# A change to a kernel

A Trainium2 kernel in Tile for eight cores. Each change is traced through the code before it is run; then its result is given, and at the end why.

## The inputs

From the reference program:

~~~python
kernel_name = 'mk_seq_preln_d1_jaxref_r4_5cbb7b'
_drawn_inputs = setup_float32
def setup_float32(seed: int=0):
    np.random.seed(seed)
    _w = jnp.asarray
    def _L0_attn_setup():
        import jax, jax.numpy as jnp
        import numpy as np
        B, S, E = (2, 1024, 256)
        H = 16
        W = 64
        def _chunk3(x):
            prev = jnp.pad(x[:, :-1], ((0, 0), (1, 0), (0, 0), (0, 0), (0, 0)))
            nxt = jnp.pad(x[:, 1:], ((0, 0), (0, 1), (0, 0), (0, 0), (0, 0)))
            return jnp.stack([prev, x, nxt], axis=-1)
        key = jax.random.key(0)
        ks = jax.random.split(key, 4)
        hs = jax.random.normal(ks[0], (B, S, E), jnp.float32)
        def lin(k):
            kw, kb = jax.random.split(k)
            return (jax.random.normal(kw, (E, E), jnp.float32) * 0.02, jax.random.normal(kb, (E,), jnp.float32) * 0.02)
        Wq, bq = lin(ks[1])
        Wk, bk = lin(ks[2])
        Wv, bv = lin(ks[3])
        return {'hidden_states': hs, 'Wq': Wq, 'bq': bq, 'Wk': Wk, 'bk': bk, 'Wv': Wv, 'bv': bv}
    _L0_attn_in = _L0_attn_setup()
    def _L0_ffn_setup():
        import jax, jax.numpy as jnp
        import numpy as np
        D = 256
        H = 1024
        E = 8
        TOPK = 2
        CAP_F = 1.25
        key = jax.random.key(0)
        ks = jax.random.split(key, 6)
        sc = 0.02
        return {'x': jax.random.normal(ks[0], (4, 512, D), jnp.float32), 'Wg': jax.random.normal(ks[1], (D, E), jnp.float32) * sc, 'bg': jnp.zeros((E,), jnp.float32), 'W1': jax.random.normal(ks[2], (E, D, H), jnp.float32) * sc, 'W2': jax.random.normal(ks[3], (E, D, H), jnp.float32) * sc, 'W3': jax.random.normal(ks[4], (E, H, D), jnp.float32) * sc}
    _L0_ffn_in = _L0_ffn_setup()
    _d = {'L0_attn_hidden_states': _L0_attn_in['hidden_states'], 'L0_attn_Wq': _L0_attn_in['Wq'], 'L0_attn_bq': _L0_attn_in['bq'], 'L0_attn_Wk': _L0_attn_in['Wk'], 'L0_attn_bk': _L0_attn_in['bk'], 'L0_attn_Wv': _L0_attn_in['Wv'], 'L0_attn_bv': _L0_attn_in['bv'], 'L0_ffn_Wg': _L0_ffn_in['Wg'], 'L0_ffn_bg': _L0_ffn_in['bg'], 'L0_ffn_W1': _L0_ffn_in['W1'], 'L0_ffn_W2': _L0_ffn_in['W2'], 'L0_ffn_W3': _L0_ffn_in['W3']}
    _x0 = _d['L0_attn_hidden_states']
    _d['L0_attn_hidden_states'] = jax.random.normal(jax.random.fold_in(jax.random.key(0), 1), (32, 512, 256), dtype=_x0.dtype)
    del _x0
    return _d
def setup_float32(seed=0):
    import zlib
    import numpy as np
    out = dict(_drawn_inputs(seed))
    spreads = {'L0_ffn_bg': (0.0, 0.749)}
    factors = {'L0_attn_Wq': 8.0,
     'L0_attn_bq': 8.0,
     'L0_attn_Wk': 8.0,
     'L0_attn_bk': 200.0,
     'L0_attn_bv': 2.787,
     'L0_ffn_Wg': 3.457,
     'L0_ffn_W1': 3.033,
     'L0_ffn_W2': 3.0,
     'L0_ffn_W3': 2.999}
    for name, (base, spread) in spreads.items():
        noise = np.random.default_rng([zlib.crc32(name.encode()), seed]).standard_normal(out[name].shape)
        drawn = base * np.exp(spread * noise) if base else spread * noise
        out[name] = jnp.asarray(drawn.astype(out[name].dtype))
    for name, factor in factors.items():
        out[name] = (out[name] * factor).astype(out[name].dtype)
    return out
def setup_inputs():
    return {k: jnp.asarray(v).astype(jnp.bfloat16) for k, v in setup_float32(0).items()}
~~~

## The kernel

This version passes the check below. Parts that the changes do not touch are left out, as marked.

~~~python
from contextlib import ExitStack
from itertools import chain
import concourse.bass as bass
import concourse.tile as tile
from concourse import mybir
from concourse.libnrt import PhysicalAddress, logical_to_physical_core_id
from concourse.masks import make_identity
from concourse.replica_groups import get_dma_mask_from_physical
from concourse.kernels.custom_comms.mesh import (
    tile_mesh_alltoall_device,
)
BF = mybir.dt.bfloat16
F16 = mybir.dt.float16
F32 = mybir.dt.float32
I32 = mybir.dt.int32
U32 = mybir.dt.uint32
ALU = mybir.AluOpType
ACTF = mybir.ActivationFunctionType
AX = mybir.AxisListType
NSTEP = 4
NE = 8
CAP = 2560
EPS = 1e-5
T1 = 2
PHASES = ((0, 1), (1, T1))
NPASS = -(-(18 - 1 - T1) // T1)
HALF = 1024
VS = 4096
RW = 304
BIG = 65536.0
DEN_LO = 1e-20
DEN_HI = 1e30
REDO = 32
GROUPS = [list(range(8))]
def input_shard_spec():
    return {}
def bc(ap, shape):
    return ap.to_broadcast(shape)
class K:
    def __init__(self, tc, ins, outs):
        self.tc = tc
        self.nc = tc.nc
        self.ins = ins
        self.out = outs[0]
    def consts(self, pool, psum):
        nc, ins = self.nc, self.ins
        self.ident = pool.tile([128, 128], F16, name="ident")
        make_identity(nc, self.ident[:])
        self.identb = identb = pool.tile([128, 128], BF, name="identb")
        make_identity(nc, identb[:])
        ones = pool.tile([128, 128], F16, name="ones")
        nc.vector.memset(ones[:], 1.0)
        self.ones = ones
        self.c128 = pool.tile([128, 128], F16, name="c128")
        nc.vector.memset(self.c128[:], 1.0 / 128)
        def mask(name, pattern, base, cm, op):
            m = pool.tile([128, 128], F16, name=name)
            nc.gpsimd.affine_select(m[:], ones[:], pattern, op, 0.0, base=base, channel_multiplier=cm)
            return m
        self.tri_incl = mask("tri_incl", [[1, 128]], 0, -1, ALU.is_ge)
        tri_strict = mask("tri_strict", [[1, 128]], 0, -1, ALU.is_gt)
        lt16 = mask("lt16", [[16, 8], [0, 16]], -1, -1, ALU.is_ge)
        le16b = pool.tile([128, 128], F16, name="le16b")
        nc.gpsimd.affine_select(
            le16b[:], ones[:], [[16, 8], [0, 16]], ALU.is_ge, 0.0, base=15, channel_multiplier=-1
        )
        self.m_lt = lt16
        self.m_le = le16b
        self.m_eq = pool.tile([128, 128], F16, name="m_eq")
        nc.vector.tensor_copy(self.m_eq[:], tri_strict[:])
        self.m_all0 = pool.tile([128, 128], F16, name="m_all0")
        p0 = pool.tile([128, 1], F32, name="p0")
        self.p0 = p0
        pi = pool.tile([128, 1], I32, name="pi")
        nc.gpsimd.iota(pi[:], [[0, 1]], base=0, channel_multiplier=1)
        pb = pool.tile([128, 1], I32, name="pb")
        nc.vector.tensor_single_scalar(pb[:], pi[:], 15, ALU.bitwise_and)
        nc.vector.tensor_single_scalar(p0[:], pb[:], 0.0, ALU.is_equal)
        nc.vector.tensor_scalar(self.m_all0[:], ones[:], p0[:], None, ALU.mult)
        self.m_pre = pool.tile([128, 128], F16, name="m_pre")
        nc.vector.tensor_scalar(self.m_pre[:], lt16[:], p0[:], None, ALU.mult)
        po = pool.tile([128, 1], I32, name="po")
        nc.vector.tensor_single_scalar(po[:], pi[:], 16, ALU.bitwise_and)
        modd = pool.tile([128, 1], F32, name="modd")
        nc.vector.tensor_single_scalar(modd[:], po[:], 0.0, ALU.not_equal)
        meven = pool.tile([128, 1], F32, name="meven")
        nc.vector.tensor_single_scalar(meven[:], po[:], 0.0, ALU.is_equal)
        self.modd, self.meven = modd, meven
        self.iota8 = pool.tile([128, 8], U32, name="iota8")
        nc.gpsimd.iota(self.iota8[:], [[1, 8]], base=0, channel_multiplier=0)
        nc.vector.tensor_single_scalar(self.base_loc[:], self.iota8[:], float(VS), ALU.mult)
        self.floor1 = pool.tile([128, 8], F32, name="floor1")
        nc.vector.tensor_single_scalar(self.floor1[:], self.base_loc[:], 128.0, ALU.add)
        i128 = pool.tile([128, 128], I32, name="i128")
        nc.gpsimd.iota(i128[:], [[1, 128]], base=0, channel_multiplier=0)
        self.iota128 = pool.tile([128, 128], F16, name="iota128")
        nc.vector.tensor_copy(self.iota128[:], i128[:])
        ih = pool.tile([128, 8, 3], I32, name="ih")
        nc.gpsimd.iota(ih[:], [[VS // 128, 8], [1, 3]], base=0, channel_multiplier=0)
        self.hlist = pool.tile([128, 24], F16, name="hlist")
        self.hlist0 = pool.tile([128, 24], F16, name="hlist0")
        nc.gpsimd.tensor_copy(self.hlist0[:], ih[:].rearrange("p a b -> p (a b)"))
        nc.gpsimd.tensor_copy(self.hlist[:], self.hlist0[:])
        ni = pool.tile([128, 16], I32, name="ni")
        nc.gpsimd.iota(ni[:], [[512, 4], [16, 4]], base=0, channel_multiplier=1)
        p48 = pool.tile([128, 1], I32, name="p48")
        nc.vector.tensor_single_scalar(p48[:], pi[:], 4, ALU.arith_shift_right)
        p48f = pool.tile([128, 1], F32, name="p48f")
        nc.vector.tensor_single_scalar(p48f[:], p48[:], 48.0, ALU.mult)
        self.nidx = pool.tile([128, 16], F32, name="nidx")
        nc.vector.tensor_scalar(self.nidx[:], ni[:], p48f[:], None, ALU.add)
        self.trash = [pool.tile([128, 1], F32, name=f"trash{ph}") for ph in range(2)]
        for ph in range(2):
            nc.vector.tensor_single_scalar(self.trash[ph][:], pi[:], float(HALF * (ph + 1)), ALU.add)
        self.mhalf = pool.tile([128, 4], F32, name="mhalf")
        nc.gpsimd.memset(self.mhalf[:], -0.5)
        cnt = pool.tile([128, 2], I32, name="cnt")
        nc.gpsimd.iota(cnt[:, 0:1], [[0, 1]], base=0, channel_multiplier=1)
        nc.gpsimd.iota(cnt[:, 1:2], [[0, 1]], base=127, channel_multiplier=-1)
        cf = pool.tile([128, 2], F32, name="cf")
        nc.vector.tensor_copy(cf[:], cnt[:])
        ge1 = pool.tile([128, 2], F32, name="ge1")
        nc.vector.tensor_single_scalar(ge1[:], cf[:], 63.5, ALU.is_lt)
        z1 = pool.tile([128, 2], F32, name="z1")
        nc.vector.tensor_single_scalar(z1[:], cf[:], 0.5, ALU.is_gt)
        nc.vector.tensor_mul(ge1[:], ge1[:], z1[:])
        nc.vector.tensor_mul(cf[:], cf[:], ge1[:])
# ... lines 128 to 130 left out
        for i, nm in enumerate(["Wq", "Wk", "Wv"]):
            w = pool.tile([128, 2, 256], BF, name="wld", bufs=2)
            nc.scalar.dma_start(w[:], ins["L0_attn_" + nm][:, :].rearrange("(t p) d -> p t d", p=128))
            ps = psum.tile([128, 2, 256], BF, name="tp", tag="tp")
            for t in range(2):
                for k in range(2):
                    nc.tensor.transpose(
                        ps[:, k, t * 128:(t + 1) * 128], w[:, t, k * 128:(k + 1) * 128], identb[:]
                    )
            o = pool.tile([128, 2, 256], BF, name="wT" + nm)
            if i == 0:
                nc.vector.tensor_single_scalar(o[:], ps[:], 0.25, ALU.mult)
            else:
                nc.vector.tensor_copy(o[:], ps[:])
            wT.append(o)
        self.WqT, self.WkT, self.WvT = wT
        bq16 = pool.tile([128, 2], BF, name="bq16")
# ... lines 148 to 150 left out
        self.bq = pool.tile([128, 2], F32, name="bq")
        nc.vector.tensor_single_scalar(self.bq[:], bq16[:], 0.25, ALU.mult)
        bk16 = pool.tile([128, 2], BF, name="bk16")
# ... lines 154 to 156 left out
        bk32 = pool.tile([128, 2], F32, name="bk32")
        nc.vector.tensor_single_scalar(bk32[:], bk16[:], -1.0, ALU.mult)
        hm = pool.tile([128, 8], F32, name="hm")
        nc.gpsimd.memset(hm[:], 1.0)
        hm2 = pool.tile([128, 8], F32, name="hm2")
        nc.gpsimd.affine_select(hm2[:], hm[:], [[-16, 8]], ALU.is_ge, 0.0, base=0, channel_multiplier=1)
        hm3 = pool.tile([128, 8], F32, name="hm3")
        nc.gpsimd.affine_select(hm3[:], hm2[:], [[16, 8]], ALU.is_ge, 0.0, base=15, channel_multiplier=-1)
        self.BKn = pool.tile([128, 2, 8], F16, name="BKn")
        for g in range(2):
            nc.vector.tensor_scalar(self.BKn[:, g, :], hm3[:], bk32[:, g:g + 1], None, ALU.mult)
        self.bv = pool.tile([128, 256], BF, name="bv")
        nc.scalar.dma_start(self.bv[:], ins["L0_attn_bv"][:].unsqueeze(0).to_broadcast([128, 256]))
        self.bg = pool.tile([128, 8], BF, name="bg")
        nc.scalar.dma_start(self.bg[:], ins["L0_ffn_bg"][:].unsqueeze(0).to_broadcast([128, 8]))
        self.Wg = pool.tile([128, 2, 8], BF, name="Wg")
        nc.scalar.dma_start(self.Wg[:], ins["L0_ffn_Wg"][:, :].rearrange("(k p) e -> p k e", p=128))
    def load_weights(self, pool, es):
        nc, ins = self.nc, self.ins
        for e in es:
            w1 = pool.tile([128, 2, 1024], BF, name=f"W1_{e}", bufs=1)
            nc.sync.dma_start(w1[:], ins["L0_ffn_W1"][e].rearrange("(k p) h -> p k h", p=128))
            w2 = pool.tile([128, 2, 1024], BF, name=f"W2_{e}", bufs=1)
            nc.sync.dma_start(w2[:], ins["L0_ffn_W2"][e].rearrange("(k p) h -> p k h", p=128))
            w3 = pool.tile([128, 8, 256], BF, name=f"W3_{e}", bufs=1)
            nc.sync.dma_start(w3[:], ins["L0_ffn_W3"][e].rearrange("(k p) d -> p k d", p=128))
            self.W1.append(w1)
            self.W2.append(w2)
            self.W3.append(w3)
    def rstd(self, pool, mv, tag):
        nc = self.nc
        ve = pool.tile([128, 4], F32, name="ve", tag=tag + "ve")
        nc.vector.tensor_single_scalar(ve[:], mv[:, :, 1], EPS, ALU.add)
        r = pool.tile([128, 4], F32, name="rs", tag=tag + "rs")
        nc.gpsimd.tensor_tensor(r[:], ve[:], self.mhalf[:], ALU.pow)
        nb = pool.tile([128, 4], F32, name="nb", tag=tag + "nb")
        nc.gpsimd.tensor_tensor(nb[:], mv[:, :, 0], r[:], ALU.mult)
        nc.gpsimd.tensor_scalar(nb[:], nb[:], -1.0, None, ALU.mult)
        return ve, r, nb
    def load_x(self, j):
        nc = self.nc
        x = self.ins["L0_attn_hidden_states"]
        xt = self.apool.tile([128, 4, 256], BF, name=f"xt{j}", bufs=1)
        nc.sync.dma_start(
            xt[:], x[bass.ds(self.pid + 8 * j, 1), :, :].rearrange("b (t p) d -> p (b t) d", p=128)
        )
        self.xt.append(xt)
    def norm1(self, j):
        nc, pool = self.nc, self.apool
        xt = self.xt[j]
        st = pool.tile([128, 4, 6], F32, name="st")
        mv = pool.tile([128, 4, 2], F32, name="mv")
# ... lines 209 to 217 left out
        xh = pool.tile([128, 4, 256], F16, name=f"xh{j % 3}", bufs=1)
        self.xh.append(xh)
        for t in range(4):
            nc.gpsimd.tensor_scalar(
                xh[:, t, :], xt[:, t, :], rs[:, t:t + 1], nb[:, t:t + 1], ALU.mult, ALU.add
            )
        yield
        yield
    def front(self, j, safe=False):
# ... lines 227 to 229 left out
        xT = pool.tile([128, 2, 576], F16, name="xT", bufs=1)
# ... lines 231 to 235 left out
        QT = pool.tile([128, 2, 512], F16, name="QT")
        Kb = pool.tile([128, 2, 8, 2, 64], F16, name="Kb")
# ... lines 238 to 240 left out
        for g in range(2):
            pss = []
            for W in (self.WqT, self.WkT):
                ps = self.pp.tile([128, 512], F32, name="pj", tag="pj")
                for k in range(2):
                    nc.tensor.matmul(
                        ps[:], W[:, k, g * 128:(g + 1) * 128], xT[:, k, 0:512], start=(k == 0), stop=(k == 1)
                    )
                pss.append(ps)
            yield
            Kr = pool.tile([128, 512], F16, name="Kr")
            nc.scalar.copy(Kr[:], pss[1][:])
            nc.vector.tensor_scalar(QT[:, g, :], pss[0][:], self.bq[:, g:g + 1], None, ALU.add)
            for par, m in ((0, self.meven), (1, self.modd)):
                nc.vector.tensor_scalar(
# ... lines 256 to 258 left out
        for w2 in range(2):
            pss = []
            for w in (2 * w2, 2 * w2 + 1):
                sh = w // 2
                ps = self.pp.tile([128, 2, 256], F32, name="pj", tag="pj")
                for ci in range(2):
                    c = 4 * (w % 2) + 2 * ci + sh
                    for k in range(2):
                        nc.tensor.matmul(
                            ps[:, ci, :], xT[:, k, c * 64:c * 64 + 128], self.WvT[:, k, :],
                            start=(k == 0), stop=False,
                        )
                    nc.tensor.matmul(ps[:, ci, :], self.c128[:], self.bv[:], start=False, stop=True)
                pss.append(ps)
            yield
            for w, ps in zip((2 * w2, 2 * w2 + 1), pss):
                sh = w // 2
                for par in range(2):
# ... lines 277 to 280 left out
                    if c < 6:
                        copy(Vb[lo:lo + 64, c:c + 3:2, :, par * 17:par * 17 + 16], src)
                    else:
                        for ci in range(2):
                            copy(Vb[lo:lo + 64, (c + 2 * ci) % 8, :, par * 17:par * 17 + 16], src[:, ci])
            yield
        ps = self.pp.tile([128, 2, 16], F32, name="pj", tag="pj")
        for mi, m in ((0, 0), (1, 3)):
            for g in range(2):
                nc.tensor.matmul(
                    ps[:, mi, g * 8:(g + 1) * 8], QT[:, g, m * 128:(m + 1) * 128], self.BKn[:, g, :],
                    start=True, stop=True,
                )
        yield
        if safe:
            nc.vector.tensor_copy(pad[:], ps[:])
        else:
            nc.scalar.activation(pad[:], ps[:], ACTF.Exp)
        yield
    def scores(self, j, g, k):
        nc = self.nc
        xt, QT, Kb, Vb, pad = self.fr[j]
        P = self.P[g]
        lo = 128 if k == 0 else 64
        hi = 384 if k == 3 else 448
        tiles = [self.psS.tile([128, 2, 512], F32, name=f"S{h}", tag=f"S{h}") for h in range(2)]
        for h in range(2):
            for ci in range(2):
                c = 2 * k + ci
                q0 = max(0, c - 1) * 64
                q1 = min(8, c + 2) * 64
                base = 64 if ci == 0 else 256
                if c == 0:
                    base = 128
                for r in (2 * h, 2 * h + 1):
                    nc.tensor.matmul(
                        tiles[h][:, r % 2, base:base + (q1 - q0)],
                        Kb[r * 32:(r + 1) * 32, g, c, :, :],
# ... lines 319 to 323 left out
    def pv(self, j, g, m):
        nc, pool = self.nc, self.apool
        xt, QT, Kb, Vb, pad = self.fr[j]
        P = self.P[g]
        if g == 0 and m == 0:
            self.at.append(pool.tile([128, 4, 256], F32, name="at"))
            self.dn.append(pool.tile([128, 64], F32, name="dn"))
        po = self.po.tile([128, 136], F32, name="po", tag="po")
        for r in range(4):
# ... lines 333 to 337 left out
            for i, (l, c) in enumerate(srcs):
                nc.tensor.matmul(
                    po[:, r * 34:(r + 1) * 34], l, Vb[:, c, g * 4 + r, :], start=(i == 0), stop=(i == len(srcs) - 1)
                )
        self.evac = (j, g, m, po)
    def finish_pv(self):
# ... lines 344 to 351 left out
        if m in (0, 3):
            den = pool.tile([128, 8], F32, name="den")
            nc.vector.scalar_tensor_tensor(
                den[:], pad[:, m // 3, g * 8:(g + 1) * 8], self.npad[:, m // 3:m // 3 + 1], pov[:, :, 16],
                ALU.mult, ALU.add,
            )
            nc.vector.reciprocal(rec, den[:])
        else:
            nc.vector.reciprocal(rec, pov[:, :, 16])
        nc.vector.tensor_tensor(
            at[:, m, g * 128:(g + 1) * 128].rearrange("p (h d) -> p h d", d=16),
            pov[:, :, 0:16],
            rec.unsqueeze(2).to_broadcast([128, 8, 16]),
            ALU.mult,
        )
# ... lines 367 to 382 left out
            def run(gens):
                return [p for p in gens if next(p, 0) is None]
# ... lines 385 to 413 left out
    def gather_ffn0(self):
        nc, pool = self.nc, self.apool
        self.xr0 = [
            pool.tile([128, 4, 256], F16, name=f"xr0{h}", tag=f"xh{1 + h}", bufs=1) for h in range(2)
        ]
        for e in range(NE - 1):
            nc.gpsimd.indirect_dma_start(
                self.xr0[e // 4][:, e % 4, :], None, self.xin[0][:, :],
                bass.IndirectOffsetOnAxis(ap=self.idx[0][0][:, e:e + 1], axis=0),
            )
            yield
    def ffn0(self):
# ... lines 426 to 428 left out
        y4 = pool.tile([128, 4, 256], BF, name="y4", tag="xT", bufs=1)
        def T(e):
            ps = self.pp.tile([128, 2, 128], F16, name="ftp0", tag="pj")
            for k in range(2):
                nc.tensor.transpose(ps[:, k, :], xr[e // 4][:, e % 4, k * 128:(k + 1) * 128], self.ident[:])
            yield
            XT[e] = pool.tile([128, 2, 128], F16, name="XT0", tag="Kr")
            nc.vector.tensor_copy(XT[e][:], ps[:])
        def A(e, u, h):
            ps = self.psS.tile([128, 2, 4, 128], F32, name=f"ab{u}", tag=f"S{u}")
            for i, W in enumerate((self.W1[e], self.W2[e])):
                for v in range(4):
                    hh = u * 4 + v
                    for k in range(2):
                        nc.tensor.matmul(
                            ps[:, i, v, :], W[:, k, hh * 128:(hh + 1) * 128], XT[e][:, k, :],
                            start=(k == 0), stop=(k == 1),
                        )
            sl = pool.tile([128, 4, 128], F32, name="sl0", tag="QT")
# ... lines 448 to 450 left out
        def W(e, h):
            py = self.pp.tile([128, 256], F32, name="py0", tag="pj")
            for hh in range(8):
                nc.tensor.matmul(py[:], h[:, hh, :], self.W3[e][:, hh, :], start=(hh == 0), stop=(hh == 7))
            yield
            nc.scalar.activation(y4[:, e % 4, :], py[:], ACTF.Copy, scale=inf[:, 1, e:e + 1])
            yield
            nc.gpsimd.indirect_dma_start(
                self.yy[0][:, :], bass.IndirectOffsetOnAxis(ap=didx[:, e:e + 1], axis=0),
                y4[:, e % 4, :], None, compute_op=ALU.add,
            )
        hs = [None] * NE
        def seq():
            yield [T(0)]
            for e in range(NE - 1):
                hs[e] = pool.tile([128, 8, 128], BF, name="h0", tag="Kb")
                yield [A(e, 0, hs[e])]
                if e + 1 < NE - 1:
                    yield [T(e + 1), A(e, 1, hs[e])]
                else:
                    yield [A(e, 1, hs[e])]
                if e:
                    yield [W(e - 1, hs[e - 1])]
            yield [W(NE - 2, hs[NE - 2])]
        live = []
        for new in seq():
            live = [g for g in live if next(g, 0) is None]
            for g in new:
# ... lines 479 to 485 left out
    def transposes(self, src, pool, tag):
        nc = self.nc
        ps = pool.tile([128, 2, 512], F16, name="tp", tag=tag)
        for t in range(4):
            for k in range(2):
                nc.tensor.transpose(
                    ps[:, k, t * 128:(t + 1) * 128], src[:, t, k * 128:(k + 1) * 128], self.ident[:]
                )
        return ps
    def post(self, j):
        nc, pool = self.nc, self.apool
        last = j == NSTEP - 1
        xt, x1, dn = self.xt[j], self.at[j], self.dn[j]
        st = pool.tile([128, 4, 6], F32, name="st2")
        mv = pool.tile([128, 4, 2], F32, name="mv2")
        lag = 1 if last else 2
        for t in range(4 + lag):
            if t >= lag:
# ... lines 504 to 506 left out
            if t < 4:
                (nc.vector if last else nc.gpsimd).tensor_tensor(x1[:, t, :], x1[:, t, :], xt[:, t, :], ALU.add)
            if t < 3 + lag:
                yield
        ve, rs, nb = self.rstd(pool, mv, "b")
        snd = pool.tile([128, 4, RW], F16, name="snd")
        for t in range(4):
            if last and t >= 2:
                nc.scalar.activation(
                    snd[:, t, 0:256], x1[:, t, :], ACTF.Identity, bias=nb[:, t:t + 1], scale=rs[:, t:t + 1]
                )
            else:
                (nc.vector if last else nc.gpsimd).tensor_scalar(
                    snd[:, t, 0:256], x1[:, t, :], rs[:, t:t + 1], nb[:, t:t + 1], ALU.mult, ALU.add
                )
        for _ in range((5, 3, 3, 1)[j]):
            yield
        xT = pool.tile([128, 2, 512], F16, name="x2T", bufs=1)
# ... lines 525 to 528 left out
        yield
        if last:
            nc.scalar.copy(xT[:, 0, :], tp[:, 0, :])
            nc.vector.tensor_copy(xT[:, 1, :], tp[:, 1, :])
        else:
            nc.vector.tensor_copy(xT[:], tp[:])
        gd = pool.tile([128, 2, 64], F32, name="gd")
        bad = pool.tile([128, 1], F32, name="bad")
        nc.vector.tensor_single_scalar(gd[:, 0, :], dn[:], 1.0 / DEN_HI, ALU.is_ge)
        nc.vector.scalar_tensor_tensor(gd[:, 1, :], dn[:], 1.0 / DEN_LO, gd[:, 0, :], ALU.is_le, ALU.mult)
        nc.vector.tensor_reduce(bad[:], gd[:, 1, :], AX.X, ALU.min)
        nc.vector.tensor_scalar(
            snd[:, :, 264:265], bad[:].unsqueeze(1).to_broadcast([128, 4, 1]), -1.0, 1.0, ALU.mult, ALU.add
        )
        yield
        pg = self.po.tile([128, 4, 8], F32, name="pg", tag="po")
        for t in range(4):
            for k in range(2):
                nc.tensor.matmul(
                    pg[:, t, :], xT[:, k, t * 128:(t + 1) * 128], self.Wg[:, k, :], start=(k == 0), stop=(k == 1)
                )
        yield
        lg = pool.tile([128, 4, 8], F32, name="lg")
        nc.vector.tensor_tensor(lg[:], pg[:], self.bg[:].unsqueeze(1).to_broadcast([128, 4, 8]), ALU.add)
        mx = pool.tile([128, 4, 8], F32, name="mx")
        mi = pool.tile([128, 4, 8], U32, name="mi")
        for t in range(4):
            nc.vector.max(mx[:, t, :], lg[:, t, :])
        for t in range(4):
            nc.vector.max_index(mi[:, t, :], mx[:, t, :], lg[:, t, :])
        dv = pool.tile([128, 4], F32, name="dv")
        nc.vector.tensor_sub(dv[:], mx[:, :, 1], mx[:, :, 0])
        o12 = snd[:, :, 265:281].rearrange("p t (c e) -> p t c e", c=2)
        nc.vector.tensor_tensor(
            o12, self.iota8[:].unsqueeze(1).unsqueeze(1).to_broadcast([128, 4, 2, 8]),
            mi[:, :, 0:2].unsqueeze(3).to_broadcast([128, 4, 2, 8]), ALU.is_equal,
        )
        nc.vector.tensor_add(snd[:, :, 256:264], snd[:, :, 265:273], snd[:, :, 273:281])
        yield
        th = pool.tile([128, 4], F32, name="th")
        nc.scalar.activation(th[:], dv[:], ACTF.Tanh, scale=0.5)
        for _ in range((2, 1, 1, 1)[j]):
            yield
        pc = self.po.tile([128, 5, 9], F32, name="pc", tag="po")
        for t in range(4):
            for u in range(t + 1):
                nc.tensor.matmul(
                    pc[:, t, 0:8],
                    (self.tri_incl if u == t else self.ones)[:],
                    snd[:, u, 256:264],
                    start=(u == 0),
                    stop=(u == t),
                )
        for u in range(4):
            nc.tensor.matmul(pc[:, 4, :], self.ones[:], snd[:, u, 256:265], start=(u == 0), stop=(u == 3))
        yield
        nc.vector.tensor_scalar(snd[:, :, 281], th[:], -0.5, 0.5, ALU.mult, ALU.add)
        nc.vector.tensor_scalar(snd[:, :, 282], th[:], 0.5, 0.5, ALU.mult, ALU.add)
        nc.vector.tensor_copy(snd[:, :, 283:291], pc[:, 0:4, 0:8])
        nc.vector.tensor_copy(snd[:, :, 291:300], pc[:, 4:5, :].to_broadcast([128, 4, 9]))
        yield
        rcv = self.apool.tile([128, 4, RW], F16, name="rcv")
        tile_mesh_alltoall_device(
            self.tc, rcv[:], snd[:], "R (S p) t f -> S (R p) t f", replica_groups=GROUPS
        )
        for ph in range(0 if j < 2 else 1, 2):
            for t in range(4):
                nc.sync.dma_start(self.nview(self.xin[ph], j, t), rcv[:, t, 0:256])
        for _ in range((4, 4, 4, 3)[j]):
            yield
        S = [128, 4, 8]
        pr = self.po.tile([128, 7, 9], F32, name="pr", tag="po")
        for t in range(4):
            for u in range(4):
                m = self.m_le if u < t else (self.m_eq if u == t else self.m_lt)
                nc.tensor.matmul(pr[:, t, 0:8], m[:], rcv[:, u, 256:264], start=(u == 0), stop=(u == 3))
        nc.tensor.matmul(pr[:, 5, :], self.m_pre[:], rcv[:, 0, 291:300], start=True, stop=True)
        for u in range(4):
            nc.tensor.matmul(pr[:, 4, 0:8], self.ones[:], rcv[:, u, 256:264], start=(u == 0), stop=(u == 3))
        nc.tensor.matmul(pr[:, 6, :], self.m_all0[:], rcv[:, 0, 291:300], start=True, stop=True)
        vals = self.vals[:, j]
        for a in range(2):
            eng = nc.vector if last else nc.gpsimd
            eng.tensor_copy(vals[:, a, :, 0], self.nidx[:, j * 4:(j + 1) * 4])
            eng.tensor_copy(vals[:, a, :, 1], rcv[:, :, 281 + a])
        yield
        slot = pool.tile(S, F32, name="slot")
        gp = pool.tile([128, 8], F32, name="gp")
        seq = pool.tile(S, F32, name="seq")
        nc.vector.tensor_tensor(gp[:], pr[:, 5, 0:8], self.base_glb[:, 0:8], ALU.add)
        nc.vector.tensor_tensor(
            slot[:], pr[:, 0:4, 0:8], self.base_loc[:].unsqueeze(1).to_broadcast(S), ALU.add
        )
        nc.vector.tensor_tensor(seq[:], rcv[:, :, 283:291], gp[:].unsqueeze(1).to_broadcast(S), ALU.add)
        nc.vector.tensor_scalar(seq[:], seq[:], CAP + 0.5, BIG, ALU.is_gt, ALU.mult)
        nc.vector.tensor_add(slot[:], slot[:], seq[:])
        prod = pool.tile([128, 2, 4, 8], F32, name="prod")
        nc.vector.tensor_tensor(
            prod[:], rcv[:, :, 265:281].rearrange("p t (c e) -> p c t e", c=2),
            slot[:].unsqueeze(1).to_broadcast([128, 2, 4, 8]), ALU.mult,
        )
        ia = pool.tile([128, 8], F32, name="ia")
        nc.vector.tensor_reduce(ia[:], prod[:].rearrange("p c t e -> p (c t) e"), AX.X, ALU.add)
        ii = pool.tile([128, 8], I32, name="ii")
        nc.vector.tensor_copy(ii[:], ia[:])
        hl = pool.tile([128, 2, 8], I32, name="hl")
        nc.vector.tensor_single_scalar(hl[:, 0], ii[:], 7, ALU.arith_shift_right)
        nc.vector.tensor_single_scalar(hl[:, 1], ii[:], 127, ALU.bitwise_and)
        hf = self.hf[:, j]
        nc.vector.tensor_copy(hf, hl[:])
        nc.vector.tensor_tensor(self.base_loc[:], pr[:, 4, 0:8], self.base_loc[:], ALU.add)
        nc.vector.tensor_tensor(self.base_glb[:], pr[:, 6, :], self.base_glb[:], ALU.add)
        if j == 1:
            nc.vector.tensor_tensor(self.base_loc[:], self.base_loc[:], self.floor1[:], ALU.max)
        yield
        if j == 0:
            yield
        parts = self.digits(pool, hf, vals, 8 if last else 4)
        yield
        if last:
            yield
        pi = self.po.tile([128, 2, 24], F32, name="pi", tag="po")
        self.invert(pi, parts)
        yield
        if j == 0:
            nc.vector.tensor_copy(self.info[:], pi[:])
        else:
            nc.vector.tensor_tensor(self.info[:], pi[:], self.info[:], ALU.add)
        if j == 1:
            self.finish_route(0)
            self.gathers = self.gather_ffn0()
            for _ in range(3):
                next(self.gathers)
        ms = pool.tile([128, 4, 2], F32, name="ms")
        nc.vector.tensor_add(ms[:], rcv[:, :, 300:302], rcv[:, :, 302:304])
        res = pool.tile([128, 4, 256], BF, name="res", bufs=1)
        for t in range(4):
            nc.gpsimd.tensor_scalar(
                res[:, t, :], rcv[:, t, 0:256], ms[:, t, 1:2], ms[:, t, 0:1], ALU.mult, ALU.add
            )
        for t in range(4):
            nc.sync.dma_start(self.nview(self.yy[j // 2], j, t), res[:, t, :])
    def digits(self, pool, hf, vals, nv):
        nc = self.nc
        eq = pool.tile([128, 8, 24], F16, name="eq")
        nc.vector.tensor_tensor(
            eq[:], self.hlist[:].unsqueeze(1).to_broadcast([128, 8, 24]),
            hf[:, 0].unsqueeze(2).to_broadcast([128, 8, 24]), ALU.is_equal,
        )
        oh = pool.tile([128, 8, 2, 24], F16, name="oh", bufs=1)
        nc.vector.tensor_tensor(
            oh[:], eq[:].unsqueeze(2).to_broadcast([128, 8, 2, 24]),
            vals.rearrange("p a t c -> p (a t) c").unsqueeze(3).to_broadcast([128, 8, 2, 24]), ALU.mult,
        )
        ols = []
        for i in range(8):
            ol = pool.tile([128, 128], F16, name="ol", bufs=8)
            (nc.vector if i < nv else nc.gpsimd).tensor_scalar(
                ol[:], self.iota128[:], hf[:, 1, i:i + 1], None, ALU.is_equal
            )
            ols.append(ol)
        return ols, oh
    def invert(self, pi, parts):
        ols, oh = parts
        for i in range(8):
            self.nc.tensor.matmul(pi[:], ols[i][:], oh[:, i], start=(i == 0), stop=(i == 7))
    def nview(self, d, j, t):
        return d[j * 512:(j + 1) * 512, :].rearrange("(r t p) f -> t r p f", r=8, t=4)[t]
    def finish_route(self, ph):
        nc = self.nc
        i0, nt = PHASES[ph]
        n = NE * nt
        src = self.info[:].rearrange("p a (e i) -> p a e i", e=NE)[:, :, :, i0:i0 + nt]
        f = self.cst.tile([128, 2, NE, nt], F32, name=f"inf{ph}")
        nc.vector.tensor_single_scalar(f[:], src, float(HALF * (ph + 1) - 1), ALU.min)
        f2 = f[:].rearrange("p a e i -> p a (e i)")
        gidx = self.cst.tile([128, n], I32, name=f"gidx{ph}")
        didx = self.cst.tile([128, n], I32, name=f"didx{ph}")
        d = self.cst.tile([128, n], F32, name=f"d{ph}")
        z = self.cst.tile([128, n], F32, name=f"z{ph}")
        nc.vector.tensor_copy(gidx[:], f2[:, 0])
        nc.vector.tensor_single_scalar(z[:], f2[:, 1], 0.0, ALU.is_equal)
        nc.vector.tensor_scalar(d[:], f2[:, 0], -1.0, self.trash[ph][:], ALU.mult, ALU.add)
        nc.vector.tensor_mul(d[:], d[:], z[:])
        nc.vector.tensor_add(didx[:], d[:], f2[:, 0])
        self.idx[ph] = (gidx, didx, f2)
    def ffn(self, ph, e):
        nc, pool = self.nc, self.fpool
        i0, nt = PHASES[ph]
        N = nt * 128
        gidx, didx, inf = self.idx[ph]
        xr = pool.tile([128, nt, 256], F16, name="xr", tag=f"xr{ph}", bufs=3)
# ... lines 721 to 727 left out
        ps = self.ptf.tile([128, 2, N], F16, name="ftp", tag="ftp")
        for i in range(nt):
            for k in range(2):
                nc.tensor.transpose(
                    ps[:, k, i * 128:(i + 1) * 128], xr[:, i, k * 128:(k + 1) * 128], self.ident[:]
                )
        XT = pool.tile([128, 2, N], F16, name="XT", tag=f"XT{ph}")
        nc.vector.tensor_copy(XT[:], ps[:])
        h = pool.tile([128, 8, N], BF, name="h", tag=f"h{ph}")
        U = 512 // N
        for u in range(8 // U):
            pa = self.pab.tile([128, U, N], F32, name="pa", tag="pa")
            pb = self.pab.tile([128, U, N], F32, name="pb", tag="pb")
            for p, W in ((pa, self.W1[e]), (pb, self.W2[e])):
                for v in range(U):
                    hh = u * U + v
                    for k in range(2):
                        nc.tensor.matmul(
                            p[:, v, :], W[:, k, hh * 128:(hh + 1) * 128], XT[:, k, :], start=(k == 0), stop=(k == 1)
                        )
            sl = pool.tile([128, U, N], F32, name="sl", tag="sl")
            nc.scalar.activation(sl[:], pa[:], ACTF.Silu)
            nc.vector.tensor_tensor(h[:, u * U:(u + 1) * U, :], sl[:], pb[:], ALU.mult)
        for i in range(nt):
            py = self.pyp.tile([128, 256], F32, name="py", tag="py")
            for hh in range(8):
                nc.tensor.matmul(
                    py[:], h[:, hh, i * 128:(i + 1) * 128], self.W3[e][:, hh, :], start=(hh == 0), stop=(hh == 7)
                )
            c = e * nt + i
            y = pool.tile([128, 256], BF, name="y", tag="y", bufs=4)
            nc.scalar.activation(y[:], py[:], ACTF.Copy, scale=inf[:, 1, c:c + 1])
            nc.gpsimd.indirect_dma_start(
# ... lines 761 to 763 left out
                None,
                compute_op=ALU.add,
            )
    def run(self):
        nc, tc = self.nc, self.tc
        self.pid = nc.sync.partition_id()
        with ExitStack() as outer:
            def sb(name, bufs=1, st=outer):
                return st.enter_context(tc.sbuf_pool(name=name, bufs=bufs))
            def pm(name, bufs=1, st=outer):
                return st.enter_context(tc.psum_pool(name=name, bufs=bufs))
            self.cst = cst = sb("cst")
            dram = outer.enter_context(tc.tile_pool(name="dram", bufs=1, space=bass.MemoryType.DRAM))
            self.xin = [dram.tile([HALF * (p + 1), 256], F16, name=f"xin{p}") for p in range(2)]
            self.yy = [dram.tile([HALF * (p + 1) + 128, 256], BF, name=f"yy{p}") for p in range(2)]
            self.hf = cst.tile([128, NSTEP, 2, 8], F32, name="hf")
            self.vals = cst.tile([128, NSTEP, 2, 4, 2], F16, name="vals")
            self.info = cst.tile([128, 2, 24], F32, name="info")
            self.idx = [None, None]
            self.base_loc = cst.tile([128, 8], F32, name="base_loc")
            self.base_glb = cst.tile([128, 9], F32, name="base_glb")
            nc.vector.memset(self.base_glb[:], 0.0)
            with tc.psum_pool(name="pt0", bufs=1) as pt0:
                self.consts(cst, pt0)
            self.zt = cst.tile([128, 256], BF, name="zt")
            nc.gpsimd.memset(self.zt[:], 0.0)
            with ExitStack() as mid:
# ... lines 791 to 794 left out
                with ExitStack() as inn:
                    ap1 = sb("att1", 1, inn)
                    self.psS, self.pp = pm("psS", 1, inn), pm("pp", 2, inn)
                    self.P = [ap1.tile([128, 4, 4, 512], BF, name=f"P{g}") for g in range(2)]
                    self.Vb = [ap1.tile([128, 8, 8, 34], F16, name=f"Vb{g}") for g in range(2)]
                    self.pad = [ap1.tile([128, 2, 16], F32, name=f"pad{g}") for g in range(2)]
# ... lines 801 to 831 left out
    def tail(self):
        nc, tc = self.nc, self.tc
        with tc.sbuf_pool(name="fin", bufs=1) as fp:
            fa = fp.tile([128, 8, 4096], BF, name="fa")
            NQ = 8
# ... lines 837 to 864 left out
    def ffn_pools(self, sb, pm, st):
        self.fpool = sb("ffn", 2, st)
        self.pab, self.ptf, self.pyp = pm("pab", 2, st), pm("ptf", 1, st), pm("pyp", 1, st)
        for w in (self.W1, self.W2, self.W3):
            del w[NE - 1:]
        self.load_weights(self.fpool, [NE - 1])
    def redo(self, sb, pm):
        nc, tc = self.nc, self.tc
        nc.vector.tensor_single_scalar(self.base_loc[:], self.iota8[:], float(VS), ALU.mult)
        nc.vector.memset(self.base_glb[:], 0.0)
        nc.vector.tensor_copy(self.hlist[:], self.hlist0[:])
        for i in range(8):
# ... lines 877 to 880 left out
        with ExitStack() as inn:
# ... lines 882 to 884 left out
            self.Vb = [ap1.tile([128, 8, 8, 34], F16, name=f"Vb{g}") for g in range(2)]
            self.pad = [ap1.tile([128, 2, 16], F32, name=f"pad{g}") for g in range(2)]
            self.Ps = [ap1.tile([128, 4, 128], BF, name=f"Ps{g}") for g in range(2)]
            self.nopad = ap1.tile([128, 2], F32, name="nopad")
            nc.vector.tensor_scalar(self.nopad[:], self.haspad[:], -1.0, 3e38, ALU.add, ALU.mult)
            for g in range(2):
                nc.gpsimd.memset(self.Ps[g][:, 0, 64:128], 0.0)
# ... lines 892 to 912 left out
    def extra(self, n, sb, pm):
        with ExitStack() as inn:
            self.ffn_pools(sb, pm, inn)
            with self.tc.For_i(0, n):
                self.extra_pass()
    def safe_attention(self, j):
        nc, pool = self.nc, self.spool
        xt, QT, Kb, Vb, pad = self.fr[j]
        mx = pool.tile([128, 4, 16], F32, name="smx")
        for m in range(4):
            c0, c1 = max(0, 2 * m - 1), min(8, 2 * m + 3)
            for g in range(2):
                for r in range(4):
                    rows, h = slice(r * 32, (r + 1) * 32), g * 8 + 2 * r
                    ps = self.psr.tile([128, c1 - c0, 2, 64], F32, name="sr", tag="sr")
                    nc.tensor.matmul(
                        ps[:].rearrange("p c q i -> p (c q i)"), QT[rows, g, m * 128:(m + 1) * 128],
                        Kb[rows, g, c0:c1, :, :].rearrange("p c q i -> p (c q i)"), start=True, stop=True,
                    )
                    for half in range(2):
# ... lines 933 to 935 left out
                        nc.vector.tensor_reduce(
                            mx[hs, m, h:h + 2], ps[hs, a0:a1].rearrange("p c q i -> p q c i"), AX.XY, ALU.max
                        )
        for i in range(2):
            pm = pool.tile([128, 16], F32, name="spm")
            nc.vector.tensor_scalar(pm[:], pad[:, i], self.nopad[:, i:i + 1], None, ALU.add)
            nc.vector.tensor_max(mx[:, 3 * i], mx[:, 3 * i], pm[:])
        nm = pool.tile([128, 2, 4, 16], BF, name="snm")
        nc.vector.tensor_single_scalar(nm[:, 0], mx[:], -1.0, ALU.mult)
        res = pool.tile([128, 4, 16], F32, name="sres")
# ... lines 946 to 952 left out
        self.at.append(self.apool.tile([128, 4, 256], F32, name="at"))
        self.dn.append(self.apool.tile([128, 64], F32, name="dn"))
        for m in range(4):
            for g in range(2):
                po = self.po.tile([128, 136], F32, name="po", tag="po")
                for r in range(4):
                    rows, h = slice(r * 32, (r + 1) * 32), g * 8 + 2 * r
                    L = pool.tile([128, 2, 2, 64], BF, name="sL")
                    nc.vector.tensor_copy(L[:], nm[:, :, m, h:h + 2].unsqueeze(3).to_broadcast([128, 2, 2, 64]))
                    P = self.Ps[r % 2]
                    ps = self.psr.tile([128, 4, 128], F32, name="sk", tag="sk")
                    cs = [(i, 2 * m - 1 + i) for i in range(4) if 0 <= 2 * m - 1 + i < 8]
                    for i, c in cs:
                        nc.tensor.matmul(
                            ps[:, i, :], Kb[rows, g, c, :, :], QT[rows, g, m * 128:(m + 1) * 128],
                            start=True, stop=False,
                        )
                        for a in range(2):
                            nc.tensor.matmul(
                                ps[:, i, :], L[:, a].rearrange("p q i -> p (q i)"), self.identb[:],
                                start=False, stop=(a == 1),
                            )
                    for i, c in cs:
                        lo, hi = (0, 64, 128)[i == 3:][0], 64 if i == 0 else 128
                        nc.scalar.activation(P[:, i, lo:hi], ps[:, i, lo:hi], ACTF.Exp)
                    for i, c in cs:
                        nc.tensor.matmul(
                            po[:, r * 34:(r + 1) * 34], P[:, i, :], Vb[:, c, g * 4 + r, :],
                            start=(i == cs[0][0]), stop=(i == cs[-1][0]),
# ... lines 982 to 984 left out
    def overflow(self):
        nc, pool = self.nc, self.fpool
        ti = pool.tile([128, 3, NSTEP, 8], I32, name="ti", bufs=1)
        nc.vector.tensor_copy(ti[:, 0], self.hf[:, :, 0, :])
        nc.vector.tensor_single_scalar(ti[:, 1], ti[:, 0], 31, ALU.bitwise_and)
        tf = pool.tile([128, 2, NSTEP * 8], F32, name="tf", bufs=1)
# ... lines 991 to 995 left out
        hit = pool.tile([128, NPASS], F16, name="hit", bufs=1)
        junk = pool.tile([128, NSTEP * 8], F32, name="junk", bufs=1)
        for p in range(NPASS):
            nc.vector.tensor_single_scalar(junk[:], tf[:, 0], 1 + T1 + T1 * p - 0.5, ALU.is_ge)
            with nc.allow_low_precision("counts up to 32"):
                nc.vector.tensor_reduce(hit[:, p:p + 1], junk[:], AX.X, ALU.max)
        ps = self.pyp.tile([128, NPASS], F32, name="po_hit", tag="py")
        nc.tensor.matmul(ps[:], self.ones[:], hit[:], start=True, stop=True)
        need = pool.tile([128, NPASS + 1], F32, name="need", bufs=1)
        nc.vector.tensor_single_scalar(need[:, 0:NPASS], ps[:], 0.5, ALU.is_ge)
        nc.vector.tensor_reduce(need[:, NPASS:], need[:, 0:NPASS], AX.X, ALU.add)
        bad = pool.tile([128, 1], F32, name="badg", bufs=1)
        nc.vector.tensor_scalar(bad[:], self.base_glb[:, 8:9], 0.5, float(REDO), ALU.is_ge, ALU.mult)
        over = self.cst.tile([128, 1], I32, name="over")
        nc.vector.tensor_add(over[:], need[:, NPASS:], bad[:])
        return over
    def extra_pass(self):
        nc, pool = self.nc, self.fpool
        nc.vector.tensor_single_scalar(self.hlist[:], self.hlist[:], float(T1), ALU.add)
        pi = self.pyp.tile([128, 2, 24], F32, name="pi2", tag="py")
        for j in range(NSTEP):
            self.invert(pi, self.digits(pool, self.hf[:, j], self.vals[:, j], 4))
            if j == 0:
                nc.vector.tensor_copy(self.info[:], pi[:])
            else:
                nc.vector.tensor_tensor(self.info[:], pi[:], self.info[:], ALU.add)
        self.finish_route(1)
        for e in range(NE):
            self.ffn(1, e)
def kernel(tc, ins, outs):
    K(tc, ins, outs).run()
~~~

## The check

Each version is built for the chip and then run in the instruction-level simulator with its race detector on. The run must end, and the outputs must be finite and agree with the reference within bounds. A version can fail by a data race, a semaphore race, a deadlock, NaN or inf, wrong values, a read of memory that it has not written, or a refusal by the build. The simulator fills memory that was never written with NaN and refuses most reads of bytes that still belong to an earlier tile. Tile gives a tile its slot at its first write; tiles of one tag take their slots in the order in which the code first writes them, while other ready work may be reordered; a deadlock over slots is found when the kernel is built.

## Change 1, to the kernel above

~~~diff
--- before.py
+++ after.py
@@ -601,10 +601,10 @@
         for t in range(4):
             for u in range(4):
                 m = self.m_le if u < t else (self.m_eq if u == t else self.m_lt)
-                nc.tensor.matmul(pr[:, t, 0:8], m[:], rcv[:, u, 256:264], start=(u == 0), stop=(u == 3))
+                nc.tensor.matmul(pr[:, t, :], m[:], rcv[:, u, 256:265], start=(u == 0), stop=(u == 3))
         nc.tensor.matmul(pr[:, 5, :], self.m_pre[:], rcv[:, 0, 291:300], start=True, stop=True)
         for u in range(4):
-            nc.tensor.matmul(pr[:, 4, 0:8], self.ones[:], rcv[:, u, 256:264], start=(u == 0), stop=(u == 3))
+            nc.tensor.matmul(pr[:, 4, :], self.ones[:], rcv[:, u, 256:265], start=(u == 0), stop=(u == 3))
         nc.tensor.matmul(pr[:, 6, :], self.m_all0[:], rcv[:, 0, 291:300], start=True, stop=True)
         vals = self.vals[:, j]
         for a in range(2):
@@ -612,32 +612,44 @@
             eng.tensor_copy(vals[:, a, :, 0], self.nidx[:, j * 4:(j + 1) * 4])
             eng.tensor_copy(vals[:, a, :, 1], rcv[:, :, 281 + a])
         yield
+        eng = nc.vector if last else nc.gpsimd
+        if not last:
+            prs = pool.tile([128, 7, 9], F32, name="prs")
+            nc.vector.tensor_copy(prs[:], pr[:])
+            pr = prs
         slot = pool.tile(S, F32, name="slot")
         gp = pool.tile([128, 8], F32, name="gp")
         seq = pool.tile(S, F32, name="seq")
-        nc.vector.tensor_tensor(gp[:], pr[:, 5, 0:8], self.base_glb[:, 0:8], ALU.add)
-        nc.vector.tensor_tensor(
+        eng.tensor_tensor(gp[:], pr[:, 5, 0:8], self.base_glb[:, 0:8], ALU.add)
+        eng.tensor_tensor(
             slot[:], pr[:, 0:4, 0:8], self.base_loc[:].unsqueeze(1).to_broadcast(S), ALU.add
         )
-        nc.vector.tensor_tensor(seq[:], rcv[:, :, 283:291], gp[:].unsqueeze(1).to_broadcast(S), ALU.add)
-        nc.vector.tensor_scalar(seq[:], seq[:], CAP + 0.5, BIG, ALU.is_gt, ALU.mult)
-        nc.vector.tensor_add(slot[:], slot[:], seq[:])
+        eng.tensor_tensor(seq[:], rcv[:, :, 283:291], gp[:].unsqueeze(1).to_broadcast(S), ALU.add)
+        eng.tensor_scalar(seq[:], seq[:], CAP + 0.5, BIG, ALU.is_gt, ALU.mult)
+        eng.tensor_add(slot[:], slot[:], seq[:])
         prod = pool.tile([128, 2, 4, 8], F32, name="prod")
-        nc.vector.tensor_tensor(
+        eng.tensor_tensor(
             prod[:], rcv[:, :, 265:281].rearrange("p t (c e) -> p c t e", c=2),
             slot[:].unsqueeze(1).to_broadcast([128, 2, 4, 8]), ALU.mult,
         )
         ia = pool.tile([128, 8], F32, name="ia")
-        nc.vector.tensor_reduce(ia[:], prod[:].rearrange("p c t e -> p (c t) e"), AX.X, ALU.add)
+        if last:
+            nc.vector.tensor_reduce(ia[:], prod[:].rearrange("p c t e -> p (c t) e"), AX.X, ALU.add)
+        else:
+            for w in (4, 2):
+                eng.tensor_tensor(prod[:, :, :, 0:w], prod[:, :, :, 0:w], prod[:, :, :, w:2 * w], ALU.add)
+            eng.tensor_tensor(
+                ia[:].rearrange("p (c t) -> p c t", c=2), prod[:, :, :, 0], prod[:, :, :, 1], ALU.add
+            )
         ii = pool.tile([128, 8], I32, name="ii")
-        nc.vector.tensor_copy(ii[:], ia[:])
+        eng.tensor_copy(ii[:], ia[:])
         hl = pool.tile([128, 2, 8], I32, name="hl")
         nc.vector.tensor_single_scalar(hl[:, 0], ii[:], 7, ALU.arith_shift_right)
         nc.vector.tensor_single_scalar(hl[:, 1], ii[:], 127, ALU.bitwise_and)
         hf = self.hf[:, j]
         nc.vector.tensor_copy(hf, hl[:])
-        nc.vector.tensor_tensor(self.base_loc[:], pr[:, 4, 0:8], self.base_loc[:], ALU.add)
-        nc.vector.tensor_tensor(self.base_glb[:], pr[:, 6, :], self.base_glb[:], ALU.add)
+        eng.tensor_tensor(self.base_loc[:], pr[:, 4, 0:8], self.base_loc[:], ALU.add)
+        eng.tensor_tensor(self.base_glb[:], pr[:, 6, :], self.base_glb[:], ALU.add)
         if j == 1:
             nc.vector.tensor_tensor(self.base_loc[:], self.base_loc[:], self.floor1[:], ALU.max)
         yield
~~~

### Trace

1. The diff, hunk by hunk.
 - Hunk 1: the matmuls into `pr[:, t, :]` (t = 0..3) and `pr[:, 4, :]` now take `rcv[:, u, 256:265]`, nine columns instead of eight. `pr` is the PSUM tile [128, 7, 9] F32 under tag "po".
 - Hunk 2a: for j = 0, 1, 2 a new SBUF tile `prs` [128, 7, 9] F32 receives all of `pr`, and the name `pr` is rebound to it. `eng` is Vector for j = 3, otherwise GpSimd.
 - Hunk 2b: `gp`, `slot`, `seq`, `prod`, `ii` and the `base_loc` and `base_glb` updates move to `eng`.
 - Hunk 2c: for j < 3 the reduction into `ia` becomes a halving tree of adds inside `prod`.

2. Hunk 1, shapes. `rcv[:, u, 256:265]` is [128, 9] and `pr[:, t, :]` is [128, 9]; both have nine columns. The stationary masks are [128, 128] F16 and `rcv` is F16. The row `pr[:, 5, :]` already took nine columns from `rcv[:, 0, 291:300]`, so the tile's width agrees. The whole tile is 63 × 4 = 252 bytes per partition, inside one 2 KiB bank.

3. Who writes column 264 of `rcv`? It arrives from `snd` through `tile_mesh_alltoall_device(self.tc, rcv[:], snd[:], ...)`, which carries the full tile. In `snd`, column 264 is written for all four t by the `nc.vector.tensor_scalar(snd[:, :, 264:265], bad[:].unsqueeze(1)...` line. It is 1 − bad, with bad a minimum over products of comparisons, so it is 0 or 1. The existing matmul for `pc[:, 4, :]` already reads `snd[:, u, 256:265]`. The ninth column is therefore written and finite before the exchange.

4. Does the wider group damage a neighbour in the bank? The groups run one after another: t = 0 with u = 0..3, then t = 1, and so on, then row 5, row 4 (u = 0..3), row 6. The Trainium skill's PSUM page says that a starting matmul clears the written bits over the whole bank and quadrants but not the data, and that only an open group loses its sum by that. No group is open when the next starts: `stop=(u == 3)` precedes the next `start`. TensorE matmuls complete in program order. The columns of rows 0..6 are disjoint, offsets 9t to 9t + 8.

5. Does `nc.vector.tensor_copy(prs[:], pr[:])` read a PSUM element that was never written? Row 0: columns 0..8 by t = 0. Rows 1..3 likewise. Row 4: columns 0..8, by the widened matmul. Row 5 and row 6: columns 0..8. That is 7 × 9 = 63 of 63. Before hunk 1, column 8 of rows 0..4 was unwritten, and a whole-tile copy would have met NaN; the widening closes exactly those five columns.

6. Does GpSimd touch PSUM anywhere? For j = 0, 1, 2 `pr = prs` stands before the first `eng` operation that reads `pr`, so `pr[:, 5, 0:8]`, `pr[:, 0:4, 0:8]`, `pr[:, 4, 0:8]` and `pr[:, 6, :]` are all SBUF reads. For j = 3 `last` is true, `eng` is `nc.vector`, and `pr` remains PSUM; each instruction there has one PSUM input and one SBUF input (`base_glb` or `base_loc`), as the Vector rule permits. `prod`, `slot`, `seq`, `gp`, `ia` and `ii` are SBUF tiles.

7. Are the operations ones that GpSimd carries? Adds of two tensors with mixed dtypes already run there, as in `x1[:, t, :], xt[:, t, :], ALU.add` with F32 and BF, and so does a multiply of two F32 tensors in `rstd`. A comparison in `tensor_scalar` runs there in `digits` (`ALU.is_equal`), and a two-operation `tensor_scalar` runs there in `norm1` and `post`. `seq` combines these as `ALU.is_gt, ALU.mult` with immediates. Conversion copies also run there. The shift and bitwise operations into `hl` remain on Vector. The reduction, a free-axis one, is replaced rather than moved.

8. The access patterns. `prod` takes `rcv[:, :, 265:281]` viewed as p c t e, strides 8, RW, 1, and `slot` broadcast over c; that is a partition dim plus three free dims, with shape [128, 2, 4, 8] on all three operands. `prod[:, :, :, 0:w]` is [128, 2, 4, w], again three free dims.

9. The tree, by hand. w = 4: elements 0..3 become e + (e+4). w = 2: elements 0..1 become e + (e+2), reading 2..3 of the prior result. Last: `prod[..., 0] + prod[..., 1]` into `ia` viewed [128, 2, 4]. Every one of the eight elements is counted once. The order c-major, t-minor equals the old `p (c t)` flattening.
 Does the in-place add overlap harmfully? Output and first input coincide exactly; the second input starts at w, past the output's end. No shifted overlap exists.

10. Values. Each row of eight has one nonzero product, since `o12` is one-hot, so the sum is exact in any order. The largest slot is below 7 × 4096 + 4096 + 65536 = 98304, well under 2^24. `ii` thus receives whole numbers, and a conversion's rounding mode cannot alter them.

11. Ordering across engines. `prs` is written by Vector and read by GpSimd; `ii` is written by GpSimd and read by Vector for `hl`; `base_loc` for j = 1 is updated on GpSimd and then raised by `nc.vector.tensor_tensor(... self.floor1[:], ALU.max)`, then read on GpSimd for j = 2 and on Vector for j = 3. All are accesses to tiles, for which Tile derives the semaphores. Within GpSimd the GPSIMD page warns that cores are not synchronised between consecutive instructions; here each output partition depends only on the same partition of its inputs, so no core reads another's partitions.

12. Could the new tag close a wait cycle? With one slot, `prs` for j + 1 would wait until the readers of `prs` for j finish, the last being the `base_glb` add. Those readers need the earlier Vector copy, `base_loc`, `base_glb` and `rcv`, none of which needs anything from j + 1. So the chain runs forward, even with one slot. The PSUM slot of tag "po" is released after the Vector copy, with no GpSimd work before its release.

13. Does another user of `pr` follow? After the base updates `pr` is not named; `pi` is a separate tile. The flag column `base_glb[:, 8:9]` still receives row 6 column 8. The redo path's body is left out; it resets the two bases on Vector, and nothing printed gives it a different `post`. Growth in SBUF is 256 bytes per slot of `prs` (252 padded to a multiple of 32); the total cannot be formed from the printed lines.

14. Forecast. No fault emerges from any step. The riskiest new access is the whole-tile copy of `pr`, closed by the widened lines `rcv[:, u, 256:265]`, and next the GpSimd reads, closed by `pr = prs`. What remains is the small space growth and operand support in the builder. The version is expected to pass.

Verdict before the run: it passes the check (chance of passing: 88 in 100).

### Result

The version passed the check.

## Why change 1 passed

A near version read memory that it had not written, or went out of bounds:

~~~text
concourse.bass_interp.WorkerFailure: Worker process crashed during simulation: 1 (exit code 1), 2 (exit code 1), 3 (exit code 1), 4 (exit code 1), 5 (exit code 1), 6 (exit code 1), 7 (exit code 1), 8 (exit code 1)
Worker 1 raised RuntimeError: Attempt to read data for psum tensor pr_1495 (id: 111) accessed memory that's potentially conflicting with
- po_1399 (line 331, id: 103)
(The other workers' errors are in this exception's `raised`, and on stderr.)
~~~

From that version to this one:

~~~diff
--- before.py
+++ after.py
@@ -602,8 +602,8 @@
             for u in range(4):
                 m = self.m_le if u < t else (self.m_eq if u == t else self.m_lt)
-                nc.tensor.matmul(pr[:, t, 0:8], m[:], rcv[:, u, 256:264], start=(u == 0), stop=(u == 3))
+                nc.tensor.matmul(pr[:, t, :], m[:], rcv[:, u, 256:265], start=(u == 0), stop=(u == 3))
         nc.tensor.matmul(pr[:, 5, :], self.m_pre[:], rcv[:, 0, 291:300], start=True, stop=True)
         for u in range(4):
-            nc.tensor.matmul(pr[:, 4, 0:8], self.ones[:], rcv[:, u, 256:264], start=(u == 0), stop=(u == 3))
+            nc.tensor.matmul(pr[:, 4, :], self.ones[:], rcv[:, u, 256:265], start=(u == 0), stop=(u == 3))
         nc.tensor.matmul(pr[:, 6, :], self.m_all0[:], rcv[:, 0, 291:300], start=True, stop=True)
         vals = self.vals[:, j]
~~~

The change could most easily have broken at `nc.vector.tensor_copy(prs[:], pr[:])`, which for j < 3 reads all 63 elements of the PSUM tile where the old code read only slices. The rule, from the message and the check's text, is that most reads, this copy among them, may not touch bytes that still belong to an earlier tile.

In the near version rows 0 to 4 were written only in columns 0:8, so column 8 of those five rows, five elements per partition, was never written under `pr`. The message names that read: `pr_1495` conflicting with `po_1399`, a tile that shares tag "po" and had left its bytes there.

The two versions differ only in the matmuls of `pr[:, t, :]` and `pr[:, 4, :]`, now fed by `rcv[:, u, 256:265]`. With rows 5 and 6 already nine wide, 7 × 9 elements are written. The ninth source column is defined: `snd[:, :, 264:265]` is written before the exchange. Its sums in rows 0 to 4 are read by nothing after the copy.

The old kernel was protected by slices: `pr[:, 0:4, 0:8]`, `pr[:, 4, 0:8]`, `pr[:, 5, 0:8]` and the full `pr[:, 6, :]`. In the new version GpSimd, which cannot access PSUM by the skill page, reads these sums from `prs` and never from the PSUM tile.

On a chip. No chip run of this version is shown, and a pass in the simulator leaves that open.

The trace in hindsight. Step 5 decided it, by counting 63 of 63 written elements and naming the five columns that the widening closes. Its words "would have met NaN" are false for the near version: the run refused the read as conflicting with `po_1399`, an earlier tile's bytes. Step 12's "with no GpSimd work before its release" is too strong. For j < 3 the Vector copy is the only reader of the PSUM tile, but that copy writes `prs` and may have to wait for the GpSimd readers of an earlier `prs` in the same slot; for j = 3 there is no copy. The step's conclusion stands, since those readers belong to earlier steps. Step 10's "one nonzero product" should read at most one, since the first slot of expert 0 is 0; the sum is exact either way. The result settles the doubts of step 14 on space and on the builder's operand support. Step 13 rested partly on the left-out lines of `redo`, whose body is printed in part.

To carry over. When slice reads of a PSUM tile are replaced by one whole-tile copy, count the written elements row by row, since unwritten columns in a reused slot still belong to the earlier tile.
